# A change to a kernel

A Trainium2 kernel in raw Bass. Each change is traced through the code before it is run; then its result is given, and at the end why.

## The inputs

From the reference program:

~~~python
kernel_name = 'mk_seq_preln_d1_jaxref_r8_d3a063'
~~~

The reference program's inputs, by name, type and shape:

~~~text
L0_attn_hidden_states: float32 [16, 256, 128]
L0_attn_attn_norm_w: float32 [128]
L0_attn_Wq: float32 [128, 64]
L0_attn_Wk: float32 [128, 64]
L0_attn_Wv: float32 [128, 128]
L0_attn_Wg: float32 [128, 128]
L0_attn_Wgk1: float32 [128, 16]
L0_attn_Wgk2: float32 [16, 64]
L0_attn_bgk2: float32 [64]
L0_attn_gnorm_w: float32 [32]
L0_attn_Wo: float32 [128, 128]
L0_attn_mlp_norm_w: float32 [128]
L0_attn_W_gate: float32 [128, 352]
L0_attn_W_up: float32 [128, 352]
L0_attn_W_down: float32 [352, 128]
L0_ffn_ew: float32 [6, 3]
L0_ffn_act_w: float32 [6]
L0_ffn_We: float32 [20, 128, 128]
L0_ffn_be: float32 [20, 128]
L0_ffn_Wq: float32 [6, 128, 128]
L0_ffn_Wk: float32 [6, 128, 128]
L0_ffn_Wv: float32 [6, 128, 128]
L0_ffn_Wo: float32 [6, 128, 128]
L0_ffn_ln_g: float32 [128]
L0_ffn_ln_b: float32 [128]
~~~

## The kernel

This version passes the check below. Parts that the changes do not touch are left out, as marked.

~~~python
from contextlib import ExitStack
import numpy as np
import concourse.bass as bass
from concourse import mybir
ALU = mybir.AluOpType
ACT = mybir.ActivationFunctionType
AX_X = mybir.AxisListType.X
F32 = mybir.dt.float32
F32R = mybir.dt.float32r
BF16 = mybir.dt.bfloat16
U32 = mybir.dt.uint32
P = 128
D = 128
BATCH, T = 16, 256
TILES = BATCH * T // P
LN_EPS, RMS_EPS, FFN_LN_EPS = 1e-5, 1e-6, 1e-6
# ... lines 17 to 27 left out
NODES, MAX_PREV, EDGES = 6, 5, 20
H, DH = 8, 16
PAIRS = H // 2
KT = T // P
LIVE = 8
GROUPS = BATCH // LIVE
STEPS = NODES * LIVE * GROUPS
VW = 32
GCOL = 4
JH = H // 2
HALF = P // 2
PARTS = 3
KROWS = PARTS * DH
# ... lines 41 to 50 stand in the diff
    for c in range(NODES):
        n = min(c + 1, MAX_PREV)
        s = c - n
        out.append(dict(e=(at + n - 1, at, at + n // 2), src=(c - 1, s, s + n // 2)))
        at += n
    return out
GRAPH = graph()
# ... lines 58 to 62 left out
        self.sem, self.place, self.events = sem, place, events
    def at(self, n):
        return n * self.events + self.place
C_ID, C_CUM, C_MASK, C_MEAN, C_HEAD, C_STATE, C_SIGN, C_END = 0, 128, 256, 768, 896, 900, 1028, 1029
# ... lines 67 to 79 left out
def build(nc, a, consts, out):
    ds = bass.ds
    with ExitStack() as ctx:
# ... lines 83 to 86 left out
        bank = [ctx.enter_context(nc.psum_tensor(f"bank{n}", [P, 512], F32)) for n in range(8)]
# ... lines 88 to 90 left out
        ident = cst[:, C_ID:C_ID + P]
# ... lines 92 to 97 left out
        xall = sb("xall", [P, TILES, D])
# ... lines 99 to 109 left out
        w_fold = sb("w_fold", [P, NODES, 3, D])
        w_out = sb("w_out", [P, NODES, D])
        bcol = sb("bcol", [P, NODES, 3])
        nb5 = sb("nb5", [P, D])
        lng = sb("lng", [P, 2, D])
# ... lines 115 to 118 left out
        st = [sb(f"st{r}", [P, JH, 2 * T], F32R) for r in range(STACKS)]
        hl = [sb(f"hl{n}", [P, 4, T], F32R) for n in range(2)]
        qk = [sb(f"qk{n}", [P, 2, T])[:, :, :] for n in range(2)]
        mxp = [sb(f"mxp{n}", [P, KT, 2, MROW, JH], BF16) for n in range(2)]
        mrows = [sb(f"mrows{n}", [MCOLS, T], BF16) for n in range(2)]
# ... lines 124 to 130 stand in the diff
            def carve(*dims, rows=P):
                n = int(np.prod(dims))
                v = region[0:rows, at[0]:at[0] + n]
                at[0] += n
                assert at[0] <= UW, at[0]
                if len(dims) == 2:
                    v = v.rearrange("p (a b) -> p a b", a=dims[0])
                elif len(dims) == 3:
                    v = v.rearrange("p (a b c) -> p a b c", a=dims[0], b=dims[1])
                return v
            return carve, at
        carve, used = carver()
# ... lines 143 to 185 left out
        carve, used = carver()
# ... lines 187 to 189 left out
        wgk1T = carve(P, rows=RANK)
        wgk2 = carve(QK, rows=RANK)
        wqk = carve(2, NODES, D)
        assert used[0] <= until
        wqkv_raw = xT[:, 0:3 * NODES * D].rearrange("p (j n) -> p j n", j=3)
        wo_raw = xT[:, 18 * D:24 * D].rearrange("p (c n) -> p c n", c=NODES)
        weT = xT[:, 24 * D:30 * D].rearrange("p (b n) -> p b n", b=2)
# ... lines 197 to 213 stand in the diff
        node = carve(LIVE, NODES - 1, T)
        def names(text):
            return {n: sem(n) for n in text.split()}
        def chain(name, events):
            one, events = sem(name), events.split()
            return {e: Event(one, k + 1, len(events)) for k, e in enumerate(events)}
        L = names("x_first x_half x_in const_in wa_in gk_in wo_in mlp_in cols_in nodew_in scal_in ln_in")
        S = names("wa_ok we_t we_c fold_ps fold_ok be_t be_c "
                  "bias_w am0 eps_ok one_ok ones_ok heads_ok prep_d")
        A = names("xn_ok h_ok hT_ps hT_ok z_ps b_ps eb_ok qkp_ps qke_ok qbd_ok "
                  "v_ps v_ok g_ps eg_ok sg_ok keT_ps keT_ok kv_ps am_ok "
# ... lines 225 to 235 stand in the diff
        A.update(chain("heads", "sq_ok ms_ps msl_ok rstd_ok u_ok at_ps x2_ok ss_ok"))
        S.update(chain("gk", "gk1_t gk1_c gk_ps"))
        S.update(chain("bias", "bias_ps bias_c bo_ps bo_ok bias_f nb_b nb_ps"))
        B.update(chain("ctx", "raw_ok rawT_ps rec_ok ctxc_ok ctxT_ps ctxT_ok node_ps"))
# ... lines 240 to 243 left out
        out_d = out.rearrange("b t d -> (b t) d").rearrange("(n t p) d -> n p t d", t=KT, p=P)
        def col(v):
            return v.rearrange("(d a) -> d a", a=1)
        def slots(eng, body, prepare={}):
# ... lines 248 to 253 left out
            for n in range(ITERS - 1, ITERS + 2):
                body(*(m if m < ITERS else None for m in (n + 1, n, n - 1, n - 2)))
        class Step:
            def __init__(self, n):
                self.n = n
                self.c, self.lb = n % (NODES * LIVE) // LIVE, n % LIVE
                self.f = n // (NODES * LIVE) * LIVE + self.lb
                self.last = self.c == NODES - 1
            def nodes(self):
                whole, rest = divmod(self.n, NODES * LIVE)
                return whole * (NODES - 1) * LIVE + min(rest + 1, (NODES - 1) * LIVE)
            def uses(self, ring):
                return self.n // ring + 1
# ... lines 267 to 287 stand in the diff
            at = (bb * 2 + c // 2) * D
# ... lines 289 to 310 stand in the diff
            eng.tensor_tensor(frt[:, 0, :], frt[:, 0, :], fr, ALU.mult).then_inc(B["frd"].sem, 1)
# ... lines 312 to 329 stand in the diff
            sp.dma_start(cst[:, :], consts).then_inc(L["const_in"], 16)
            sp.dma_start(xall[:, 0:TPI, :], x_d[:, 0:TPI, :]).then_inc(L["x_first"], 16)
            sp.dma_start(cols[:, 0:1], col(a["L0_attn_attn_norm_w"])).then_inc(L["cols_in"], 16)
            sp.dma_start(cols[:, 1:2], col(a["L0_attn_mlp_norm_w"])).then_inc(L["cols_in"], 16)
            for h in range(GH):
                sp.dma_start(cols[DV * h:DV * h + DV, 2:3], col(a["L0_attn_gnorm_w"])).then_inc(L["cols_in"], 16)
            sp.dma_start(wa[:, 0:QK], a["L0_attn_Wq"]).then_inc(L["wa_in"], 16)
            sp.dma_start(wa[:, QK:2 * QK], a["L0_attn_Wk"]).then_inc(L["wa_in"], 16)
            sp.dma_start(wa[:, 2 * QK:2 * QK + D], a["L0_attn_Wv"]).then_inc(L["wa_in"], 16)
            sp.dma_start(wa[:, 2 * QK + D:], a["L0_attn_Wg"]).then_inc(L["wa_in"], 16)
            sp.dma_start(wo[:, :], a["L0_attn_Wo"]).then_inc(L["wo_in"], 16)
            sp.dma_start(wgu[:, 0, :], a["L0_attn_W_gate"]).then_inc(L["mlp_in"], 16)
            sp.dma_start(wgu[:, 1, :], a["L0_attn_W_up"]).then_inc(L["mlp_in"], 16)
            sp.dma_start(wd[:, 0:2, :], a["L0_attn_W_down"][0:256, :].rearrange("(m p) d -> p m d", p=P)).then_inc(L["mlp_in"], 16)
            sp.dma_start(wd[0:MROWS[2], 2, :], a["L0_attn_W_down"][256:MLP, :]).then_inc(L["mlp_in"], 16)
            sp.dma_start(xall[:, TPI:TILES // 2, :], x_d[:, TPI:TILES // 2, :]).then_inc(L["x_half"], 16)
            sp.dma_start(be_rows, a["L0_ffn_be"]).then_inc(L["nodew_in"], 16)
            sp.dma_start(we_raw, a["L0_ffn_We"].rearrange("e d n -> d e n")).then_inc(L["nodew_in"], 16)
# ... lines 348 to 350 left out
            sp.dma_start(wo_raw, a["L0_ffn_Wo"].rearrange("c d n -> d c n")).then_inc(L["nodew_in"], 16)
            sp.dma_start(xall[:, TILES // 2:, :], x_d[:, TILES // 2:, :]).then_inc(L["x_in"], 16)
            def stack(a):
                r, old = a.n % STACKS, at_slot(a.n, STACKS)
                if old is not None:
                    sp.wait_ge(B["x_ps"], old.n * UNITS + UNITS)
                for blk, (k, q) in enumerate(((K_HI, Q_HI), (K_HI, Q_LO), (K_LO, Q_HI))):
                    if blk == 0:
                        sp.wait_ge(B["hi_ok"], a.n + 1)
                    if blk == 1:
                        sp.wait_ge(B["lo_ok"], a.n + 1)
                    for s in range(2):
                        to = HALF * s + DH * blk
                        sp.dma_start(st[r][to:to + DH, :, :].bitcast(F32),
                                     hl[a.n % 2][HALF * s:HALF * s + HALF, k:q + 1:q - k, :].bitcast(F32))\
                            .then_inc(stacked[r], 16)
            def maxima_rows(m):
                old = at_slot(m.n, 2)
                if old is not None:
                    sp.wait_ge(B["x_ps"], old.n * UNITS + UNITS)
                else:
                    sp.wait_ge(S["ones_ok"], m.n + 1)
                sp.wait_ge(B["mt_ok"], m.n + 1)
# ... lines 374 to 386 stand in the diff
        def _(pool):
            pool.dma_start(scal[:, 0:18], a["L0_ffn_ew"].rearrange("a b -> (a b)").partition_broadcast(P)).then_inc(L["scal_in"], 16)
            pool.dma_start(scal[:, 18:24], a["L0_ffn_act_w"].partition_broadcast(P)).then_inc(L["scal_in"], 16)
            pool.dma_start(lng[:, 0, :], a["L0_ffn_ln_g"].partition_broadcast(P)).then_inc(L["ln_in"], 16)
            pool.dma_start(lng[:, 1, :], a["L0_ffn_ln_b"].partition_broadcast(P)).then_inc(L["ln_in"], 16)
# ... lines 392 to 394 left out
            for n in range(2):
                pool.memset(mst[n][:, :, :], 0.0).then_inc(S["ones_ok"], 1)
            pool.memset(ones[:, :], 1.0).then_inc(S["ones_ok"], 1)
            pool.wait_ge(L["const_in"], 16)
            pool.tensor_copy(identb[:, :], ident).then_inc(S["ones_ok"], 1)
            def first(f, i, k, j):
# ... lines 401 to 404 left out
                if i is not None:
# ... lines 406 to 408 left out
                    pool.tensor_tensor(xn, hh, xs.unsqueeze(2).to_broadcast([P, TPI, D]), ALU.mult).then_inc(A["xn_ok"], 1)
                if k is not None:
                    pool.wait_ge(A["rstd2_ok"].sem, A["rstd2_ok"].at(k))
                    pool.tensor_tensor(nn, x2, rr2.unsqueeze(2).to_broadcast([P, TPI, D]), ALU.mult).then_inc(A["n_ok"], 1)
                if k is not None:
                    tiles = xall[:, ds(TPI * k, TPI), :]
                    pool.tensor_tensor(tiles, x2, tiles, ALU.add).then_inc(A["res_ok"], 1)
            def split(a):
                to = hl[a.n % 2]
                old = at_slot(a.n, 2)
                if old is not None:
                    pool.wait_ge(stacked[old.n % STACKS], 96 * old.uses(STACKS))
                pool.wait_ge(B["qk_ok"], a.n + 1)
# ... lines 422 to 426 left out
            def split_maxima(m):
                old = at_slot(m.n, 2)
                if old is not None:
                    pool.wait_ge(B["mt_ps"], old.n + 1)
                pool.wait_ge(B["max_ok"], m.n * UNITS + UNITS)
# ... lines 432 to 437 left out
                pool.tensor_tensor(rest, flat, hi, ALU.subtract).then_inc(B["mrest_ok"], 1)
# ... lines 439 to 441 left out
                pool.tensor_tensor(low, rest, mid, ALU.subtract).then_inc(B["mlo_ok"], 1)
# ... lines 443 to 451 left out
            pool.wait_ge(A["xT_ok"], ITERS)
            for n in range(VALS):
# ... lines 454 to 473 stand in the diff
        @block.scalar
        def _(act):
# ... lines 476 to 479 left out
            act.activation(wgk1T, bank[6][0:RANK, 0:P], ACT.Copy).then_inc(S["gk1_c"].sem, 1)
            act.preload_act_table_set(LOGS)
            def first(f, i, k, j):
                if i is not None:
# ... lines 484 to 488 left out
                    act.activation(keT, bank[2][:, 0:TPI * QK].rearrange("p (t k) -> p t k", t=TPI), ACT.Copy).then_inc(A["keT_ok"], 1)
# ... lines 490 to 502 left out
                if i is not None:
                    act.wait_ge(A["g_ps"], i + 1)
                    act.activation(sg, bank[0][:, :], ACT.Tanh, scale=0.5).then_inc(A["eg_ok"], 1)
                if j is not None:
                    gate_tanh(j, 2)
                if k is not None:
# ... lines 509 to 511 left out
                    act.activation(nT, bank[5][:, :], ACT.Copy).then_inc(A["nT_ok"], 1)
                if f is not None:
                    act.wait_ge(A["hT_ps"], f + 1)
                    act.activation(hT, bank[5][:, :], ACT.Copy).then_inc(A["hT_ok"], 1)
                act.preload_act_table_set(LOGS)
                if f is not None:
                    act.wait_ge(A["za_ok"].sem, A["za_ok"].at(f))
                    act.activation(za, za, ACT.Exp).then_inc(A["e_ok"].sem, 1)
                    act.wait_ge(A["e_ok"].sem, A["e_ok"].at(f))
                    act.activation(za, za, ACT.Ln, bias=1.0).then_inc(A["l_ok"].sem, 1)
                if i is not None:
                    act.wait_ge(A["o_ps"].sem, A["o_ps"].at(i))
                    act.activation(osb, bank[0][:, :], ACT.Copy).then_inc(A["o_ok"].sem, 1)
# ... lines 525 to 528 left out
                if i is not None:
                    act.wait_ge(S["eps_ok"], 1)
                    act.wait_ge(A["ms_ps"].sem, A["ms_ps"].at(i))
                    act.activation(sq, bank[5][:, :], ACT.Ln, bias=eps_col[:, 0:1]).then_inc(A["msl_ok"].sem, 1)
                    act.wait_ge(A["msl_ok"].sem, A["msl_ok"].at(i))
                    act.activation(sq, sq, ACT.Exp, scale=-0.5).then_inc(A["rstd_ok"].sem, 1)
                if f is not None:
                    act.wait_ge(A["b_ps"], f + 1)
                    act.activation(eb, bank[1][:, :], ACT.Exp, scale=sign_col).then_inc(A["eb_ok"], 1)
                    act.wait_ge(A["v_ps"], f + 1)
                    act.activation(vsb, quads(4), ACT.Copy).then_inc(A["v_ok"], 1)
                if j is not None:
                    copy_xT(j)
            def inverse_root(v, r, n, ready, log, done, sems=A, scale=1.0):
                act.wait_ge(sems[ready].sem, sems[ready].at(n))
                act.activation(r, v, ACT.Ln, scale=scale).then_inc(sems[log].sem, 1)
                act.wait_ge(sems[log].sem, sems[log].at(n))
                act.activation(r, r, ACT.Exp, scale=-0.5).then_inc(sems[done].sem, 1)
            def copy_qk(a):
                act.wait_ge(B["qk_ps"], a.n + 1)
# ... lines 549 to 556 stand in the diff
            def gate_tanh(j, m):
                act.wait_ge(A["gate_ps"], j * MT + m + 1)
                if m == 2:
                    act.wait_ge(A["hid_ok"], j * MT + m - 1)
                act.activation(eg[0:MROWS[m], m % 2, :], bank[mlp_bank(m)][0:MROWS[m], :], ACT.Tanh, scale=0.5).then_inc(A["eg2_ok"], 1)
            def transposed_weights():
                act.wait_ge(S["be_t"], 1)
                act.activation(beT, bank[5][:, 0:EDGES], ACT.Copy).then_inc(S["be_c"], 1)
                for c in range(NODES):
                    act.wait_ge(S["we_t"], c + 1)
# ... lines 567 to 613 stand in the diff
        @block.vector
        def _(dve):
            def scale_q(c):
                return scal[:, 3 * c:3 * c + 1]
            def first(f, i, k, j):
# ... lines 619 to 626 left out
                if k is not None:
# ... lines 628 to 631 left out
                    dve.tensor_tensor(x2, quads(5), xn, ALU.add).then_inc(A["x2_ok"].sem, 1)
                if f is not None:
# ... lines 634 to 645 left out
                    dve.tensor_scalar(ve[:, 1, :], mv[:, 1, :], 1.0 + RMS_EPS, RMS_EPS * LN_EPS, ALU.mult, ALU.add).then_inc(A["ve_ok"].sem, 1)
                if k is not None:
                    dve.wait_ge(A["ss_ok"].sem, A["ss_ok"].at(k))
                    dve.tensor_scalar(ve2, ss, 1.0 / D, RMS_EPS, ALU.mult, ALU.add).then_inc(A["ve2_ok"].sem, 1)
# ... lines 650 to 733 left out
            def add_mlp(j):
                dve.wait_ge(A["y_ps"], j + 1)
                dve.wait_ge(A["res_ok"], j + 1)
                tiles = xall[:, ds(TPI * j, TPI), :]
# ... lines 738 to 764 left out
            def scores(i, t):
                dve.wait_ge(S["am0"], 1)
                dve.wait_ge(a_ps[t], i + 1)
                dve.copy_predicated(am[:, t, :], causal, bank[[4, 2][t % 2]][:, :]).then_inc(A["am_ok"], 1)
# ... lines 769 to 775 left out
            def scale_weights():
# ... lines 777 to 786 left out
                for c in range(NODES):
                    dve.wait_ge(S["fold_ps"], c + 1)
                    src = bank[3 + c % 2]
# ... lines 790 to 806 left out
            def node_biases():
                dve.wait_ge(S["bo_ps"].sem, S["bo_ps"].at(0))
                dve.tensor_tensor(bcol[:, :, 2:3], bank[7][:, 0:NODES].unsqueeze(2), scal[:, 18:24].unsqueeze(2), ALU.mult)\
# ... lines 810 to 812 left out
                dve.tensor_tensor(bcol[:, :, 2:3], bcol[:, :, 2:3], bprod[:, :, 3:4], ALU.add).then_inc(S["bias_f"].sem, 1)
                dve.wait_ge(S["bias_f"].sem, S["bias_f"].at(0))
                dve.tensor_copy(nb5w, bcol[:, NODES - 1, 2:3].to_broadcast([P, D])).then_inc(S["nb_b"].sem, 1)
# ... lines 816 to 822 stand in the diff
                    old = at_slot(s.n, 2)
# ... lines 824 to 845 stand in the diff
                dve.wait_ge(B["rec_ok"].sem, B["rec_ok"].at(d.n))
                dve.tensor_tensor(ctxc.rearrange("p t (h d) -> p (t h) d", h=H), t[:, :, 0:DH],
# ... lines 848 to 881 stand in the diff
        def _(pe):
            def mm(o, w, x, start=True, stop=True, skip=False):
                return pe.matmul(o, w, x, start=start, stop=stop, skip_group_check=skip)
            pe.wait_ge(L["const_in"], 16)
            pe.wait_ge(L["gk_in"], 48)
            pe.transpose(bank[6][0:RANK, 0:P], wgk1, ident).then_inc(S["gk1_t"].sem, 1)
            pe.wait_ge(S["gk1_c"].sem, S["gk1_c"].at(0))
            mm(bank[6][:, 128:128 + QK], wgk1T, wgk2).then_inc(S["gk_ps"].sem, 1)
            def first(f, i, k, j):
# ... lines 891 to 898 left out
                if i is not None:
                    pe.wait_ge(A["qke_ok"], i + 1)
                    mm(bank[0][:, :], wa[:, 2 * QK + D:], hT).then_inc(A["g_ps"], 1)
# ... lines 902 to 974 left out
                if f is not None:
                    mm(bank[2][:, :], wa[:, 0:2 * QK], hT).then_inc(A["qkp_ps"], 1)
# ... lines 977 to 979 left out
                if i is not None:
                    pe.wait_ge(A["sq_ok"].sem, A["sq_ok"].at(i))
                    mm(bank[5][:, :], mean_dv, sq).then_inc(A["ms_ps"].sem, 1)
# ... lines 983 to 989 left out
            def mlp_out(j):
                pe.wait_ge(A["si_ok"], j * MT + MT)
                for m in range(MT):
                    if m == MT - 1:
                        pe.wait_ge(A["hid_ok"], j * MT + MT)
                    for t in range(TPI):
                        n = mm(bank[mlp_bank(6)][:, t * P:(t + 1) * P], hid[0:MROWS[m], m, t * P:(t + 1) * P], wd[0:MROWS[m], m, :],
                               start=(m == 0 and t == 0), stop=(m == MT - 1), skip=True)
                n.then_inc(A["y_ps"], 1)
            def transpose_x1(j):
                pe.wait_ge(A["xn2_ok"], j + 1)
                for t in range(TPI):
                    n = pe.transpose(bank[mlp_bank(7)][:, t * P:(t + 1) * P], x1n[:, t, :], ident)
                n.then_inc(A["xT_ps"], 1)
            def source(s, n):
                return xT[:, s.f * T:s.f * T + T] if n < 0 else node[:, s.lb, n, :]
            def project_qk(a):
# ... lines 1007 to 1026 stand in the diff
                   qbd[:, :, t * P:(t + 1) * P]).then_inc(a_ps[t], 1)
            def gate(j, m):
                mm(bank[mlp_bank(m)][0:MROWS[m], :], wgu[:, 0, m * P:m * P + MROWS[m]], nT).then_inc(A["gate_ps"], 1)
            def up(j, m):
                mm(bank[mlp_bank(MT + m)][0:MROWS[m], :], wgu[:, 1, m * P:m * P + MROWS[m]], nT).then_inc(A["up_ps"], 1)
# ... lines 1032 to 1034 left out
            def fold_weights():
                pe.wait_ge(L["nodew_in"], 16 * 6)
                pe.transpose(bank[5][:, 0:EDGES], be_rows, ident[0:EDGES, 0:EDGES]).then_inc(S["be_t"], 1)
# ... lines 1038 to 1055 left out
            def biases():
                for c in range(NODES):
                    for j in range(3):
                        e = GRAPH[c]["e"][j]
                        k = mm(bank[6][:, 3 * c + j:3 * c + j + 1], stacked_heads(j, c), beT[:, e:e + 1])
                k.then_inc(S["bias_ps"].sem, 1)
            def node_biases():
                pe.wait_ge(S["bias_c"].sem, S["bias_c"].at(0))
                for c in range(NODES):
                    k = mm(bank[7][:, c:c + 1], wo_raw[:, c, :], bprod[:, c, 2:3])
                k.then_inc(S["bo_ps"].sem, 1)
            def last_bias():
# ... lines 1068 to 1175 stand in the diff
            node_slots(phase)
_INS = ['L0_attn_hidden_states', 'L0_attn_attn_norm_w', 'L0_attn_Wq', 'L0_attn_Wk', 'L0_attn_Wv', 'L0_attn_Wg', 'L0_attn_Wgk1',
        'L0_attn_Wgk2', 'L0_attn_bgk2', 'L0_attn_gnorm_w', 'L0_attn_Wo', 'L0_attn_mlp_norm_w', 'L0_attn_W_gate', 'L0_attn_W_up',
# ... lines 1179 to 1195 left out
~~~

## The check

Each version is built for the chip and then run in the instruction-level simulator with its race detector on. The run must end, and the outputs must be finite and agree with the reference within bounds. A version can fail by a data race, a semaphore race, a deadlock, NaN or inf, wrong values, a read of memory that it has not written, or a refusal by the build. The simulator fills memory that was never written with NaN and refuses most reads of bytes that still belong to an earlier tile.

## Change 1, to the kernel above

~~~diff
--- before.py
+++ after.py
@@ -41,10 +41,11 @@
 MROW = 3
 MCOLS = 2 * MROW * JH
 UNITS = 8
-S_AT, M_AT, V_AT, X_AT, D_AT, Z_AT = 2, 3, 3, 4, 5, 6
+S_AT, M_AT, X_AT, D_AT, Z_AT, W_AT = 2, 3, 4, 5, 6, 7
 STACKS = 5
 VALS = 3
-RING = (0, 1, 2, 3, 7)
+S_RING, X_RING = (0, 1, 2), (3, 4, 5)
+IN, OUT = 6, 7
 K_HI, K_LO, Q_HI, Q_LO = range(4)
 def graph():
     out, at = [], 0
@@ -124,7 +125,7 @@
         mst = [sb(f"mst{n}", [P, JH, T], BF16) for n in range(2)]
         ones = sb("ones", [P, P], BF16)
         identb = sb("identb", [P, P], BF16)
-        UW = 18600
+        UW = 21640
         region = sb("region", [P, UW])
         def carver():
             at = [0]
@@ -197,17 +198,18 @@
         be_rows = xT[0:EDGES, 30 * D:31 * D]
         carve, used = carver()
         vaug = [carve(KT, H * VW) for _ in range(VALS)]
-        probT = carve(KT * H, T)
+        probT = [carve(KT * H, T) for _ in range(2)]
         raw = carve(2 * T)
         rec = carve(KT * H)
         ctxc = carve(KT, D)
-        ctxT = [carve(T) for _ in range(2)]
+        ctxT = carve(T)
         mx = [carve(KT * 2 * JH) for _ in range(2)]
         mrest = carve(KT * 2 * JH)
         fy = carve(KT, D)
+        fyn = carve(KT, D)
         fst = carve(KT, 6)
-        fmv = carve(KT)
-        fsm = carve(3, KT)
+        fag = carve(KT, 2)
+        fmean = carve(KT)
         fve = carve(KT)
         fr = carve(KT)
         frt = carve(3, KT)
@@ -225,11 +227,12 @@
                   "n_ok nT_ps nT_ok gate_ps up_ps eg2_ok si_ok hid_ok y_ps res_ok x1_ok xn2_ok "
                   "xT_ps xT_ok t1_ok xa_ok")
         B = names("qk_ps v_ps2 qk_ok hi_ok lo_ok vals_ok s_ps max_ok mhi_ok mrest_ok mmid_ok mlo_ok mt_ps mt_ok x_ps exp_ok pv_ok "
-                  "node_ok vones fy_free out_stored last_stored")
+                  "node_ok vones out_ok out_stored last_stored")
         A.update(chain("ln1", "bn1 sm1 sd1 mv1 ve_ok rl ra rb rc rstd1_ok"))
         A.update(chain("rms2", "ve2_ok r2l r2a r2b r2c rstd2_ok"))
         A.update(chain("ln2", "bn2 sm2 sd2 mv2 ve3_ok r3l r3a r3b r3c rstd3_ok"))
-        B.update(chain("fin", "fin_read fbn fsm fsd fve_ok frl fra frb frc frd fr_ok fc_ok fyn_ok fg_ok fb_ok"))
+        B.update(chain("fin", "fin_read fbn fag_ok fve_ok frl fra frb frc frd fr_ok fnb_ok fyn_ok"))
+        B.update(chain("fout", "fg_ok fb_ok"))
         A.update(chain("logsig", "zb_ok za_ok e_ok l_ok gl_ok"))
         A.update(chain("state", "kvs_ok s2_ok s3_ok"))
         A.update(chain("outs", "o_ps o_ok"))
@@ -267,21 +270,12 @@
         def at_slot(t, behind):
             return Step(t - behind) if 0 <= t - behind < STEPS else None
         def node_slots(body):
-            for t in range(STEPS + Z_AT):
-                body(t, *(at_slot(t, n) for n in (0, S_AT, M_AT, X_AT, D_AT, Z_AT)))
-        def ring_place(t, k, kind, s):
-            return 16 * t + 4 * k + 2 * kind + s
-        def ring_bank(t, k, kind, s):
-            return bank[RING[ring_place(t, k, kind, s) % len(RING)]]
-        def bank_free(pe, t, k, kind, s):
-            p = ring_place(t, k, kind, s) - len(RING)
-            while p >= 0:
-                step = at_slot(p // 16, (S_AT, X_AT)[p // 2 % 2])
-                if step is not None:
-                    done = B["exp_ok"] if p // 2 % 2 else B["max_ok"]
-                    pe.wait_ge(done, step.n * UNITS + p // 4 % 4 * 2 + p % 2 + 1)
-                    return
-                p -= len(RING)
+            for t in range(STEPS + W_AT):
+                body(t, *(at_slot(t, n) for n in (0, S_AT, M_AT, X_AT, D_AT, Z_AT, W_AT)))
+        def s_bank(s, k, e):
+            return bank[S_RING[(s.n * UNITS + 2 * k + e) % len(S_RING)]]
+        def x_bank(x, k, e):
+            return bank[X_RING[(x.n * UNITS + 2 * k + e) % len(X_RING)]]
         def unit(k):
             return k // 2, k % 2
         def update(bb, c):
@@ -289,22 +283,15 @@
             return bank[[3, 1][c % 2]][0:QK, at:at + D]
         def final_norm(eng, z):
             f = z.f
-            eng.wait_ge(B["fbn"].sem, B["fbn"].at(f))
-            eng.tensor_tensor(fsm[:, 0, :], fst[:, :, 1], fst[:, :, 4], ALU.add)
-            eng.tensor_tensor(fsm[:, 1, :], fst[:, :, 1], fst[:, :, 4], ALU.subtract)
-            eng.tensor_tensor(fsm[:, 2, :], fst[:, :, 2], fst[:, :, 5], ALU.add).then_inc(B["fsm"].sem, 1)
-            eng.wait_ge(B["fsm"].sem, B["fsm"].at(f))
-            eng.tensor_tensor(fsm[:, 1, :], fsm[:, 1, :], fsm[:, 1, :], ALU.mult)
-            eng.tensor_scalar(fmv, fsm[:, 0, :], 0.5, None, ALU.mult)
-            eng.tensor_scalar(fsm[:, 2, :], fsm[:, 2, :], 4.0 / D, 4.0 * FFN_LN_EPS, ALU.mult, ALU.add).then_inc(B["fsd"].sem, 1)
-            eng.wait_ge(B["fsd"].sem, B["fsd"].at(f))
-            eng.tensor_tensor(fve, fsm[:, 2, :], fsm[:, 1, :], ALU.add).then_inc(B["fve_ok"].sem, 1)
+            eng.wait_ge(B["fag_ok"].sem, B["fag_ok"].at(f))
+            eng.tensor_scalar(fmean, fag[:, :, 0], -1.0, None, ALU.mult)
+            eng.tensor_scalar(fve, fag[:, :, 1], 1.0, FFN_LN_EPS, ALU.mult, ALU.add).then_inc(B["fve_ok"].sem, 1)
         def final_root(eng, z):
             f = z.f
             eng.wait_ge(B["fra"].sem, B["fra"].at(f))
             eng.tensor_tensor(frt[:, 0, :], fr, fr, ALU.mult)
             eng.tensor_scalar(frt[:, 1, :], fr, 1.5, None, ALU.mult)
-            eng.tensor_scalar(frt[:, 2, :], fve, -0.125, None, ALU.mult).then_inc(B["frb"].sem, 1)
+            eng.tensor_scalar(frt[:, 2, :], fve, -0.5, None, ALU.mult).then_inc(B["frb"].sem, 1)
             eng.wait_ge(B["frb"].sem, B["frb"].at(f))
             eng.tensor_tensor(frt[:, 0, :], frt[:, 0, :], frt[:, 2, :], ALU.mult).then_inc(B["frc"].sem, 1)
             eng.wait_ge(B["frc"].sem, B["frc"].at(f))
@@ -312,18 +299,16 @@
             eng.wait_ge(B["frd"].sem, B["frd"].at(f))
             eng.tensor_tensor(fr, frt[:, 0, :], frt[:, 1, :], ALU.add).then_inc(B["fr_ok"].sem, 1)
             eng.wait_ge(B["fr_ok"].sem, B["fr_ok"].at(f))
-            eng.tensor_tensor(fy, fy, fmv.unsqueeze(2).to_broadcast([P, KT, D]), ALU.subtract).then_inc(B["fc_ok"].sem, 1)
-            eng.wait_ge(B["fc_ok"].sem, B["fc_ok"].at(f))
-            eng.tensor_tensor(fy, fy, fr.unsqueeze(2).to_broadcast([P, KT, D]), ALU.mult).then_inc(B["fyn_ok"].sem, 1)
-        def final_scale(eng, z):
-            f = z.f
+            eng.tensor_tensor(fmean, fmean, fr, ALU.mult).then_inc(B["fnb_ok"].sem, 1)
+        def final_scale(eng, w):
+            f = w.f
             tiles = xall[:, ds(f * KT, KT), :]
             eng.wait_ge(B["fyn_ok"].sem, B["fyn_ok"].at(f))
-            eng.tensor_tensor(fy, fy, lng[:, 0:1, :].to_broadcast([P, KT, D]), ALU.mult).then_inc(B["fg_ok"].sem, 1)
+            eng.tensor_tensor(fyn, fyn, lng[:, 0:1, :].to_broadcast([P, KT, D]), ALU.mult).then_inc(B["fg_ok"].sem, 1)
             eng.wait_ge(B["fg_ok"].sem, B["fg_ok"].at(f))
-            eng.tensor_tensor(fy, fy, lng[:, 1:2, :].to_broadcast([P, KT, D]), ALU.add).then_inc(B["fb_ok"].sem, 1)
+            eng.tensor_tensor(fyn, fyn, lng[:, 1:2, :].to_broadcast([P, KT, D]), ALU.add).then_inc(B["fb_ok"].sem, 1)
             eng.wait_ge(B["fb_ok"].sem, B["fb_ok"].at(f))
-            eng.tensor_tensor(tiles, fy, tiles, ALU.add).then_inc(B["fy_free"], 1)
+            eng.tensor_tensor(tiles, fyn, tiles, ALU.add).then_inc(B["out_ok"], 1)
         block = ctx.enter_context(nc.Block())
         @block.sync
         def _(sp):
@@ -374,13 +359,13 @@
                 for s in range(2):
                     of = s * MROW * JH
                     sp.dma_start(mst[m.n % 2][HALF * s:HALF * s + MROW, :, :], mrows[m.n % 2][of:of + MROW * JH, :]).then_inc(m_in[m.n % 2], 16)
-            def phase(t, a, s, m, x, d, z):
+            def phase(t, a, s, m, x, d, z, w):
                 if m is not None:
                     maxima_rows(m)
                 if a is not None:
                     stack(a)
             node_slots(phase)
-            sp.wait_ge(B["fy_free"], BATCH + 1)
+            sp.wait_ge(B["out_ok"], BATCH)
             sp.dma_start(out_d[BATCH - 1], xall[:, (BATCH - 1) * KT:BATCH * KT, :]).then_inc(B["last_stored"], 16)
             sp.wait_ge(B["last_stored"], 16)
         @block.gpsimd
@@ -454,20 +439,19 @@
                 v = vaug[n].rearrange("p k (h w) -> p k h w", w=VW)
                 pool.memset(v[:, :, :, DH + 1:], 0.0)
                 pool.memset(v[:, :, :, DH:DH + 1], 1.0).then_inc(B["vones"], 1)
-            pool.memset(fy, 0.0).then_inc(B["fy_free"], 1)
-            def phase(t, a, s, m, x, d, z):
+            def phase(t, a, s, m, x, d, z, w):
                 if m is not None:
                     split_maxima(m)
+                if w is not None and w.last and w.n < STEPS - 1:
+                    final_scale(pool, w)
+                    pool.wait_ge(B["out_ok"], w.f + 1)
+                    pool.dma_start(out_d[w.f], xall[:, w.f * KT:w.f * KT + KT, :]).then_inc(B["out_stored"], 16)
                 here = z is not None and z.last and z.n < STEPS - 1
                 if here:
                     final_norm(pool, z)
+                    final_root(pool, z)
                 if a is not None:
                     split(a)
-                if here:
-                    final_root(pool, z)
-                    final_scale(pool, z)
-                    pool.wait_ge(B["fy_free"], z.f + 2)
-                    pool.dma_start(out_d[z.f], xall[:, z.f * KT:z.f * KT + KT, :]).then_inc(B["out_stored"], 16)
             pool.wait_ge(L["ln_in"], 32)
             node_slots(phase)
             pool.wait_ge(B["out_stored"], 16 * (BATCH - 1))
@@ -549,8 +533,8 @@
                 old = at_slot(a.n, 2)
                 if old is not None:
                     act.wait_ge(B["lo_ok"], old.n + 1)
-                act.activation(qk[a.n % 2][:, 0, :], bank[6][:, 0:T], ACT.Identity, bias=bcol[:, a.c, 1:2])
-                act.activation(qk[a.n % 2][:, 1, :], bank[6][:, T:2 * T], ACT.Identity, bias=bcol[:, a.c, 0:1]).then_inc(B["qk_ok"], 1)
+                act.activation(qk[a.n % 2][:, 0, :], bank[IN][:, 0:T], ACT.Identity, bias=bcol[:, a.c, 1:2])
+                act.activation(qk[a.n % 2][:, 1, :], bank[IN][:, T:2 * T], ACT.Identity, bias=bcol[:, a.c, 0:1]).then_inc(B["qk_ok"], 1)
             def copy_xT(j):
                 act.wait_ge(A["xT_ps"], j + 1)
                 act.activation(xT[:, ds(j * TOK, TOK)], bank[mlp_bank(7)][:, :], ACT.Copy).then_inc(A["xT_ok"], 1)
@@ -567,47 +551,55 @@
                     if c >= 2:
                         act.wait_ge(S["fold_ps"], c - 1)
                     act.activation(weT[:, c % 2, :], bank[6 + c % 2][:, 0:3 * D], ACT.Copy).then_inc(S["we_c"], 1)
-            def exps(t, x, k):
+            def exps(x, k):
                 g, kt = unit(k)
-                for s in range(2):
-                    u = x.n * UNITS + 2 * k + s
+                for e in range(2):
+                    u = x.n * UNITS + 2 * k + e
                     act.wait_ge(B["x_ps"], u + 1)
-                    if x.n > 0 and kt == 0 and s == 0:
-                        act.wait_ge(B["pv_ok"], 2 * (x.n - 1) + g + 1)
-                    to = probT[:, kt * H:kt * H + H, :].rearrange("p (j s) q -> p j s q", s=2)[:, 2 * g:2 * g + 2, s, :]
-                    act.activation(to, ring_bank(t, k, 1, s)[:, :].rearrange("p (j q) -> p j q", j=2), ACT.Exp).then_inc(B["exp_ok"], 1)
+                    if x.n > 1 and k == 0 and e == 0:
+                        act.wait_ge(B["pv_ok"], x.n - 1)
+                    to = probT[x.n % 2][:, kt * H:kt * H + H, :].rearrange("p (j s) q -> p j s q", s=2)[:, 2 * g:2 * g + 2, e, :]
+                    act.activation(to, x_bank(x, k, e)[:, :].rearrange("p (j q) -> p j q", j=2), ACT.Exp).then_inc(B["exp_ok"], 1)
             def copy_node(z):
                 act.wait_ge(B["node_ps"].sem, B["node_ps"].at(z.n))
-                act.activation(node[:, z.lb, z.c, :], bank[4 + z.n % 2][:, T:2 * T], ACT.Identity, bias=bcol[:, z.c, 2:3])\
+                act.activation(node[:, z.lb, z.c, :], bank[OUT][:, T:2 * T], ACT.Identity, bias=bcol[:, z.c, 2:3])\
                     .then_inc(B["node_ok"], 1)
             def copy_vals(m):
                 act.wait_ge(B["v_ps2"], m.n + 1)
                 if m.n < VALS:
                     act.wait_ge(B["vones"], m.n + 1)
                 v = vaug[m.n % VALS].rearrange("p k (h w) -> p k h w", w=VW)
-                act.activation(v[:, :, :, 0:DH], bank[6][:, 0:T].rearrange("p (k h d) -> p k h d", k=KT, h=H), ACT.Copy).then_inc(B["vals_ok"], 1)
+                act.activation(v[:, :, :, 0:DH], bank[IN][:, 0:T].rearrange("p (k h d) -> p k h d", k=KT, h=H), ACT.Copy).then_inc(B["vals_ok"], 1)
             def copy_ctxT(d):
                 act.wait_ge(B["ctxT_ps"].sem, B["ctxT_ps"].at(d.n))
-                act.activation(ctxT[d.n % 2], bank[4 + d.n % 2][:, 0:T], ACT.Copy).then_inc(B["ctxT_ok"].sem, 1)
-            def phase(t, a, s, m, x, d, z):
-                if x is not None:
-                    exps(t, x, 0)
+                act.activation(ctxT, bank[OUT][:, 0:T], ACT.Copy).then_inc(B["ctxT_ok"].sem, 1)
+            def final_rows(z):
+                act.wait_ge(B["fnb_ok"].sem, B["fnb_ok"].at(z.f))
+                if z.f > 0:
+                    act.wait_ge(B["out_ok"], z.f)
+                for t in range(KT):
+                    n = act.activation(fyn[:, t, :], fy[:, t, :], ACT.Identity, scale=fr[:, t:t + 1], bias=fmean[:, t:t + 1])
+                n.then_inc(B["fyn_ok"].sem, 1)
+            def phase(t, a, s, m, x, d, z, w):
                 if z is not None and not z.last:
                     copy_node(z)
+                if x is not None:
+                    exps(x, 0)
+                    exps(x, 1)
+                if z is not None and z.last:
+                    inverse_root(fve, fr, z.f, "fve_ok", "frl", "fra", B)
                 if a is not None:
                     copy_qk(a)
                 if x is not None:
-                    exps(t, x, 1)
+                    exps(x, 2)
+                if d is not None:
+                    copy_ctxT(d)
                 if m is not None:
                     copy_vals(m)
                 if x is not None:
-                    exps(t, x, 2)
+                    exps(x, 3)
                 if z is not None and z.last:
-                    inverse_root(fve, fr, z.f, "fve_ok", "frl", "fra", B, 0.25)
-                if d is not None:
-                    copy_ctxT(d)
-                if x is not None:
-                    exps(t, x, 3)
+                    final_rows(z)
             slots(act, first)
             act.preload_act_table_set(LOGS)
             node_slots(phase)
@@ -816,7 +808,7 @@
             def last_bias():
                 dve.wait_ge(S["nb_ps"].sem, S["nb_ps"].at(0))
                 dve.tensor_copy(nb5[:, :], bank[6][:, 256:256 + D]).then_inc(S["prep_d"], 1)
-            def maxes(t, s, k):
+            def maxes(s, k):
                 qt, g = unit(k)
                 for e in range(2):
                     dve.wait_ge(B["s_ps"], s.n * UNITS + 2 * k + e + 1)
@@ -824,22 +816,22 @@
                     if old is not None and k == 0 and e == 0:
                         dve.wait_ge(B["mlo_ok"], old.n + 1)
                     to = (qt * 2 + e) * JH + 2 * g
-                    dve.tensor_reduce(mx[s.n % 2][:, to:to + 2], ring_bank(t, k, 0, e)[:, :].rearrange("p (j k) -> p j k", j=2), AX_X, ALU.max,
+                    dve.tensor_reduce(mx[s.n % 2][:, to:to + 2], s_bank(s, k, e)[:, :].rearrange("p (j k) -> p j k", j=2), AX_X, ALU.max,
                                       negate=True).then_inc(B["max_ok"], 1)
             def copy_raw(d):
-                dve.wait_ge(B["pv_ok"], 2 * d.n + 2)
+                dve.wait_ge(B["pv_ok"], d.n + 1)
                 if d.n > 0:
                     dve.wait_ge(B["rawT_ps"].sem, B["rawT_ps"].at(d.n - 1))
-                dve.tensor_copy(raw, bank[4 + d.n % 2][:, :]).then_inc(B["raw_ok"].sem, 1)
+                dve.tensor_copy(raw, bank[OUT][:, :]).then_inc(B["raw_ok"].sem, 1)
             def copy_rows(m):
                 dve.wait_ge(B["mt_ps"], m.n + 1)
                 old = at_slot(m.n, 2)
                 if old is not None:
                     dve.wait_ge(m_in[old.n % 2], 32 * old.uses(2))
-                dve.tensor_copy(mrows[m.n % 2][:, :], bank[4 + (m.n + 1) % 2][0:MCOLS, 0:P].bitcast(BF16)).then_inc(B["mt_ok"], 1)
+                dve.tensor_copy(mrows[m.n % 2][:, :], bank[IN][0:MCOLS, 0:P].bitcast(BF16)).then_inc(B["mt_ok"], 1)
             def normalise(d):
                 dve.wait_ge(B["rawT_ps"].sem, B["rawT_ps"].at(d.n))
-                t = bank[4 + d.n % 2][:, :].rearrange("p (a w) -> p a w", w=VW)
+                t = bank[OUT][:, :].rearrange("p (a w) -> p a w", w=VW)
                 dve.reciprocal(rec, t[:, :, DH]).then_inc(B["rec_ok"].sem, 1)
                 if d.n > 0:
                     dve.wait_ge(B["ctxT_ps"].sem, B["ctxT_ps"].at(d.n - 1))
@@ -848,34 +840,39 @@
                                   rec.unsqueeze(2).to_broadcast([P, KT * H, DH]), ALU.mult).then_inc(B["ctxc_ok"].sem, 1)
             def final_sum(z):
                 dve.wait_ge(B["node_ps"].sem, B["node_ps"].at(z.n))
-                dve.wait_ge(B["fy_free"], z.f + 1)
-                dve.tensor_tensor(fy, bank[4 + z.n % 2][:, T:2 * T].rearrange("p (t d) -> p t d", t=KT),
+                if z.f > 0:
+                    dve.wait_ge(B["fyn_ok"].sem, B["fyn_ok"].at(z.f - 1))
+                dve.tensor_tensor(fy, bank[OUT][:, T:2 * T].rearrange("p (t d) -> p t d", t=KT),
                                   nb5[:, :].unsqueeze(1).to_broadcast([P, KT, D]), ALU.add).then_inc(B["fin_read"].sem, 1)
                 dve.wait_ge(B["fin_read"].sem, B["fin_read"].at(z.f))
                 for t in range(KT):
                     k = dve.bn_stats(fst[:, t, :], fy[:, t, :])
                 k.then_inc(B["fbn"].sem, 1)
-            def phase(t, a, s, m, x, d, z):
+                dve.wait_ge(B["fbn"].sem, B["fbn"].at(z.f))
+                for t in range(KT):
+                    k = dve.bn_aggr(fag[:, t, :], fst[:, t, :])
+                k.then_inc(B["fag_ok"].sem, 1)
+            def phase(t, a, s, m, x, d, z, w):
                 if s is not None:
-                    maxes(t, s, 0)
+                    maxes(s, 0)
                 if z is not None and z.last:
                     final_sum(z)
                     if z.n == STEPS - 1:
-                        dve.wait_ge(L["ln_in"], 32)
                         final_norm(dve, z)
                         final_root(dve, z)
-                        final_scale(dve, z)
-                if d is not None:
-                    copy_raw(d)
+                if w is not None and w.n == STEPS - 1:
+                    dve.wait_ge(L["ln_in"], 32)
+                    final_scale(dve, w)
                 if s is not None:
-                    maxes(t, s, 1)
+                    maxes(s, 1)
                 if m is not None:
                     copy_rows(m)
                 if d is not None:
+                    copy_raw(d)
                     normalise(d)
                 if s is not None:
-                    maxes(t, s, 2)
-                    maxes(t, s, 3)
+                    maxes(s, 2)
+                    maxes(s, 3)
             slots(dve, first, {0: biases, 1: node_biases, 2: last_bias})
             node_slots(phase)
         @block.tensor
@@ -1007,20 +1004,23 @@
                 g = GRAPH[a.c]["src"]
                 if a.c > 0:
                     pe.wait_ge(B["node_ok"], Step(a.n - LIVE).nodes())
+                m = at_slot(a.n, M_AT)
                 if a.n > 0:
                     pe.wait_ge(B["qk_ok"], a.n)
-                old = at_slot(a.n, M_AT)
-                if old is not None:
-                    pe.wait_ge(B["vals_ok"], old.n)
-                mm(bank[6][:, 0:T], w_fold[:, a.c, 1, :], source(a, g[1]))
-                mm(bank[6][:, T:2 * T], w_fold[:, a.c, 0, :], source(a, g[0])).then_inc(B["qk_ps"], 1)
+                if m is not None:
+                    pe.wait_ge(B["mt_ok"], m.n + 1)
+                    if m.n > 0:
+                        pe.wait_ge(B["vals_ok"], m.n)
+                mm(bank[IN][:, 0:T], w_fold[:, a.c, 1, :], source(a, g[1]))
+                mm(bank[IN][:, T:2 * T], w_fold[:, a.c, 0, :], source(a, g[0])).then_inc(B["qk_ps"], 1)
             def project_v(m, a):
                 if a is not None:
                     pe.wait_ge(B["qk_ok"], a.n + 1)
-                elif m.n > 0:
+                else:
+                    pe.wait_ge(B["mt_ok"], m.n + 1)
                     pe.wait_ge(B["vals_ok"], m.n)
                 for kt in range(KT):
-                    k = mm(bank[6][:, kt * P:(kt + 1) * P], source(m, GRAPH[m.c]["src"][2])[:, kt * P:(kt + 1) * P], w_fold[:, m.c, 2, :])
+                    k = mm(bank[IN][:, kt * P:(kt + 1) * P], source(m, GRAPH[m.c]["src"][2])[:, kt * P:(kt + 1) * P], w_fold[:, m.c, 2, :])
                 k.then_inc(B["v_ps2"], 1)
             def heads_scores(i, t):
                 mm(bank[[4, 2][t % 2]][:, :].rearrange("p (h c) -> p h c", h=GH), ke[:, t * P:(t + 1) * P],
@@ -1068,108 +1068,114 @@
                 pe.wait_ge(S["nb_b"].sem, S["nb_b"].at(0))
                 mm(bank[6][:, 256:256 + D], nb5w, ident).then_inc(S["nb_ps"].sem, 1)
                 pe.wait_ge(S["prep_d"], 1)
-            def scores(t, s, k):
+            def scores(s, k):
                 qt, g = unit(k)
                 r = s.n % STACKS
                 if k == 0:
                     pe.wait_ge(stacked[r], 96 * s.uses(STACKS))
                 for e in range(2):
-                    bank_free(pe, t, k, 0, e)
+                    before = s.n * UNITS + 2 * k + e - len(S_RING)
+                    if before >= 0:
+                        pe.wait_ge(B["max_ok"], before + 1)
                 for n in range(2):
                     for e in range(2):
                         rows, j = slice(HALF * e, HALF * e + KROWS), 2 * g + n
-                        i = mm(ring_bank(t, k, 0, e)[:, n * T:n * T + T], st[r][rows, j, T + qt * P:T + qt * P + P], st[r][rows, j, 0:T])
+                        i = mm(s_bank(s, k, e)[:, n * T:n * T + T], st[r][rows, j, T + qt * P:T + qt * P + P], st[r][rows, j, 0:T])
                         if n == 1:
                             i.then_inc(B["s_ps"], 1)
-            def weights(t, x, k):
+            def weights(x, k):
                 g, kt = unit(k)
                 r = x.n % STACKS
                 if k == 0:
                     pe.wait_ge(m_in[x.n % 2], 32 * x.uses(2))
                 for e in range(2):
                     rows = slice(HALF * e, HALF * e + HALF)
-                    bank_free(pe, t, k, 1, e)
-                    mm(ring_bank(t, k, 1, e)[:, :].rearrange("p (j q) -> p j q", j=2), ones[rows, :], mst[x.n % 2][rows, 2 * g:2 * g + 2, :], stop=False, skip=True)
+                    before = x.n * UNITS + 2 * k + e - len(X_RING)
+                    if before >= 0:
+                        pe.wait_ge(B["exp_ok"], before + 1)
+                    mm(x_bank(x, k, e)[:, :].rearrange("p (j q) -> p j q", j=2), ones[rows, :], mst[x.n % 2][rows, 2 * g:2 * g + 2, :], stop=False, skip=True)
                 for n in range(2):
                     for e in range(2):
                         rows, j = slice(HALF * e, HALF * e + KROWS), 2 * g + n
-                        i = mm(ring_bank(t, k, 1, e)[:, n * T:n * T + T], st[r][rows, j, kt * P:kt * P + P], st[r][rows, j, T:2 * T],
+                        i = mm(x_bank(x, k, e)[:, n * T:n * T + T], st[r][rows, j, kt * P:kt * P + P], st[r][rows, j, T:2 * T],
                                start=False, skip=True)
                         if n == 1:
                             i.then_inc(B["x_ps"], 1)
             def transpose_maxima(m):
                 pe.wait_ge(B["mlo_ok"], m.n + 1)
-                out_free(m.n - 1)
-                to = bank[4 + (m.n + 1) % 2][0:MCOLS, 0:P].bitcast(BF16)
+                if m.n > 0:
+                    pe.wait_ge(B["vals_ok"], m.n)
+                else:
+                    pe.wait_ge(B["qk_ok"], M_AT)
+                to = bank[IN][0:MCOLS, 0:P].bitcast(BF16)
                 for qt in range(KT):
                     k = pe.transpose(to[:, qt * P:qt * P + P], mxp[m.n % 2][:, qt, :, :, :].rearrange("p s a j -> p (s a j)"), identb[:, :])
                 k.then_inc(B["mt_ps"], 1)
-            def out_free(n):
-                if n >= 2:
-                    old = Step(n - 2)
+            def pv(d):
+                pe.wait_ge(B["exp_ok"], d.n * UNITS + UNITS)
+                pe.wait_ge(B["vals_ok"], d.n + 1)
+                if d.n > 0:
+                    old = Step(d.n - 1)
                     if old.last:
                         pe.wait_ge(B["fin_read"].sem, B["fin_read"].at(old.f))
                     else:
                         pe.wait_ge(B["node_ok"], old.nodes())
-            def pv(x, g):
-                pe.wait_ge(B["exp_ok"], x.n * UNITS + 4 * (g + 1))
-                if g == 0:
-                    pe.wait_ge(B["vals_ok"], x.n + 1)
-                    out_free(x.n)
-                    if x.n + 1 < STEPS:
-                        pe.wait_ge(B["mt_ok"], x.n + 2)
-                for kt in range(KT):
-                    for j in range(GCOL):
-                        h = g * GCOL + j
-                        k = mm(bank[4 + x.n % 2][32 * j:32 * j + 32, g * T:(g + 1) * T], vaug[x.n % VALS][:, kt, VW * h:VW * h + VW],
-                               probT[:, kt * H + h, :], start=(kt == 0), stop=(kt == KT - 1), skip=True)
+                for g in range(2):
+                    for kt in range(KT):
+                        for j in range(GCOL):
+                            h = g * GCOL + j
+                            k = mm(bank[OUT][32 * j:32 * j + 32, g * T:(g + 1) * T], vaug[d.n % VALS][:, kt, VW * h:VW * h + VW],
+                                   probT[d.n % 2][:, kt * H + h, :], start=(kt == 0), stop=(kt == KT - 1), skip=True)
                 k.then_inc(B["pv_ok"], 1)
             def transpose_raw(d):
                 pe.wait_ge(B["raw_ok"].sem, B["raw_ok"].at(d.n))
                 for qt in range(KT):
                     for g in range(2):
                         to = (qt * 2 + g) * P
-                        k = pe.transpose(bank[4 + d.n % 2][:, to:to + P], raw[:, g * T + qt * P:g * T + (qt + 1) * P], ident)
+                        k = pe.transpose(bank[OUT][:, to:to + P], raw[:, g * T + qt * P:g * T + (qt + 1) * P], ident)
                 k.then_inc(B["rawT_ps"].sem, 1)
             def transpose_ctx(d):
                 pe.wait_ge(B["ctxc_ok"].sem, B["ctxc_ok"].at(d.n))
                 for qt in range(KT):
-                    k = pe.transpose(bank[4 + d.n % 2][:, qt * P:(qt + 1) * P], ctxc[:, qt, :], ident)
+                    k = pe.transpose(bank[OUT][:, qt * P:(qt + 1) * P], ctxc[:, qt, :], ident)
                 k.then_inc(B["ctxT_ps"].sem, 1)
             def project(d):
-                to, prev, ctx_n = bank[4 + d.n % 2], source(d, GRAPH[d.c]["src"][0]), ctxT[d.n % 2]
+                to, prev = bank[OUT], source(d, GRAPH[d.c]["src"][0])
                 pe.wait_ge(B["ctxT_ok"].sem, B["ctxT_ok"].at(d.n))
                 if not d.last:
                     mm(to[:, T:2 * T], w_res[:, d.c, :], prev, stop=False)
-                    mm(to[:, T:2 * T], w_out[:, d.c, :], ctx_n, start=False).then_inc(B["node_ps"].sem, 1)
+                    mm(to[:, T:2 * T], w_out[:, d.c, :], ctxT, start=False).then_inc(B["node_ps"].sem, 1)
                 else:
                     for t in range(KT):
                         r, o = slice(t * P, (t + 1) * P), slice(T + t * P, T + (t + 1) * P)
                         mm(to[:, o], prev[:, r], w_res[:, d.c, :], stop=False)
-                        k = mm(to[:, o], ctx_n[:, r], w_out[:, d.c, :], start=False)
+                        k = mm(to[:, o], ctxT[:, r], w_out[:, d.c, :], start=False)
                     k.then_inc(B["node_ps"].sem, 1)
-            def phase(t, a, s, m, x, d, z):
-                for k in range(4):
+            def phase(t, a, s, m, x, d, z, w):
+                for k in range(2):
                     if s is not None:
-                        scores(t, s, k)
+                        scores(s, k)
                     if x is not None:
-                        weights(t, x, k)
-                    if k == 0 and d is not None:
-                        pv(d, 1)
-                    if k == 0 and a is not None:
-                        project_qk(a)
-                    if k == 1 and m is not None:
-                        transpose_maxima(m)
-                    if k == 1 and d is not None:
-                        transpose_raw(d)
-                    if k == 1 and m is not None:
-                        project_v(m, a)
-                    if k == 2 and x is not None:
-                        pv(x, 0)
-                    if k == 2 and d is not None:
-                        transpose_ctx(d)
-                    if k == 3 and d is not None:
-                        project(d)
+                        weights(x, k)
+                if m is not None:
+                    transpose_maxima(m)
+                if d is not None:
+                    pv(d)
+                if a is not None:
+                    project_qk(a)
+                if d is not None:
+                    transpose_raw(d)
+                for k in range(2, 4):
+                    if x is not None:
+                        weights(x, k)
+                    if s is not None:
+                        scores(s, k)
+                if d is not None:
+                    transpose_ctx(d)
+                if m is not None:
+                    project_v(m, a)
+                if d is not None:
+                    project(d)
             slots(pe, first, {0: biases, 1: node_biases, 2: last_bias})
             pe.wait_ge(A["xT_ok"], ITERS)
             pe.wait_ge(S["ones_ok"], 4)
~~~

### Trace

1. Hunks in order.
- Constants: `W_AT = 7` added, `V_AT` removed, one ring of five banks becomes `S_RING` 0-2 and `X_RING` 3-5, with `IN` = 6 and `OUT` = 7.
- `UW` goes from 18600 to 21640.
- Carve: `probT` doubled, `ctxT` single, `fyn`, `fag`, `fmean` new, `fmv`, `fsm` gone.
- Semaphores: `out_ok` replaces `fy_free`; `fin` has 12 events, `fout` has 2.
- `node_slots` and the bank helpers; `bank_free` removed.
- `final_norm`, `final_root`, `final_scale` rewritten around `bn_aggr`.
- SP: the wait before the last store becomes `out_ok >= BATCH`.
- Pool: `final_scale` moves to slot w, the `fy` memset goes, `split` comes after the root.
- ACT: `exps`, `copy_node`, `copy_ctxT`, `final_rows`, new phase order.
- DVE: `maxes`, `copy_raw`, `copy_rows`, `final_sum`, phase order.
- PE: all node helpers, phase order.

2. Does the carve fit? Floats: vaug 3·512 = 1536, probT 2·4096 = 8192, raw 512, rec 16, ctxc 256, ctxT 256, mx 32, mrest 16, fy 256, fyn 256, fst 12, fag 4, fmean, fve and fr 6, frt 6, node 8·5·256 = 10240. The sum is 21596, and `assert at[0] <= UW` holds with 44 spare. The region grows by 12160 bytes per partition. Printed tiles: xall 16384, w_fold 9216, w_out 3072, st 5·8192 = 40960, hl 8192, qk 4096, mst 4096, region 86560, cst 4116. With the smaller printed ones this is near 179 KB, against the roughly 208 KiB the Trainium skill's SBUF page gives as usable. xT (at least 4096 tokens, 16384 bytes if fp32) and the weights come on top, near 206 KB of 212992 bytes. Their declarations are left out, so the total cannot be formed; it stays a residual risk.

3. Scores ring. `s_bank` uses (8n+2k+e)%3 and the wait is for `max_ok >= u-3+1`. For n=0: units 0,1,2 do not wait, unit 3 waits 1, unit 7 waits 5. For n=1, unit 8 waits `max_ok` 6. The index runs on over steps, so the waited unit is exactly the last user of the bank. `s_ps` rises e=0 then e=1 at n==1, matching `2*k+e+1`. X ring is identical with `exp_ok`. The first `weights` matmul covers 512 columns with start, and later ones use `start=False`, so the written bits are right.

4. Can PE, ACT and DVE lock in a middle phase, t=50 (a=50, s=48, m=47, x=46, d=45, z=44, w=43)? PE `scores(s,1)` unit 3 needs max unit 0: DVE `maxes(s,0)` is first. `weights(x,1)` needs exp unit 0: ACT `copy_node` (if any) needs `node_ps` of 44, from phase 49. Then `transpose_maxima(47)` needs `mlo_ok` 48, first on Pool, whose `max_ok` came from phase 49. `pv(45)` needs `exp_ok` of 45 (phase 49) and `fin_read` of step 44, which DVE issues after `maxes(s,0)`. `project_qk` needs `mt_ok` 48: DVE reaches `copy_rows` after `maxes(s,1)`, whose scores are already issued. These all move forward.

5. Second half of the phase. `transpose_raw` needs `copy_raw`, next on DVE. `scores(s,3)` unit 7 needs max unit 4, which follows `normalise`; that needs only `rawT_ps`, already issued. `weights(x,3)` needs exp units 3 and 4; ACT reaches `exps(x,2)` after `copy_qk`. `copy_ctxT` needs `transpose_ctx`, which asks nothing of later ACT work. `copy_vals` needs `project_v`, which needs `qk_ok`, already given; then `project` needs `ctxT_ok`. No cycle.

6. ACT's `inverse_root` stands before `copy_qk`, and Pool's `split` after `final_root`. Could those block one another? Pool at t=50: `split_maxima`, `final_scale(43)` needing `fyn_ok` from phase 49, `final_norm(44)` needing `fag_ok` from DVE, `final_root` needing `fra` from ACT. ACT gets there after `exps(x,1)`, with no need of `split(50)`; its `copy_qk` wants `lo_ok` of 48 only. It resolves.

7. Bank `IN`: transposed maxima, then qk, then values. The transpose waits `vals_ok >= m.n`, and `project_v(m-1)` had itself waited for qk of that phase. For m=0 it waits `qk_ok >= 3`, with exactly a=0,1,2 issued. `project_qk` waits `mt_ok`. `project_v` waits `qk_ok >= a.n+1`; in the tail (t=96, m=93) it waits `mt_ok >= 94` and `vals_ok >= 93`. Every reader is covered.

8. Bank `OUT`: `pv(d)` waits `node_ok >= old.nodes()` or `fin_read` of d-1. For old=40, f=0, `fin_read.at(0)`; for old=48, nodes() = 41, the first write of the second group. Raw, normalised and ctxT reads are each followed by a waited event. `project` starts a group that clears the written bits, but columns 0:T were already copied, and no open sum exists. Within `pv`, the g=1 starts clear bits of g=0 only after g=0 has both kt terms.

9. Buffers. `probT[x%2]` is rewritten after `pv_ok >= x.n-1`, meaning steps 0..x-2; it is raised once per step. `vaug[m%3]` was last read by pv(m-3); in phase m+3 ACT's x is m-1, so it already waited `pv_ok >= m-2`. Single `ctxT`: `ctxT_ps(d)` follows pv(d), which waited for the output of d-1. `st` ring 5: `stack(a)` waits `x_ps` of a-5, issued in phase t-1.

10. Final norm arithmetic. The old code formed 4·(var+eps), logged it with 0.25 and used -0.125. The new one takes the variance from `bn_aggr`, adds eps, uses scale 1 and -0.5: the Newton term 1.5r - 0.5·v·r³ is unchanged. `fmean` = -mean·r as bias, fr as scale, gives (y-mean)·r. Every new operand is SBUF fp32, [P,1] for scale and bias; `fst[:, t, :]` is one 6-wide record.

11. Order of the `fin` chain: `final_sum(z)` waits `fyn_ok` of f-1 before `fin_read`, so events of two f never mix, and fy, fag, fr, fmean are protected by it. `fyn` is rewritten only after `out_ok >= z.f`, given by `final_scale(w)` of f-1, earlier in Pool's same phase. All of `fy` is written before reading, so the dropped memset costs nothing.

12. Tail. At t=101, z=95: DVE runs norm and root itself, other DVE slots empty; ACT's `final_rows` waits `out_ok >= 15`, from Pool with w=94. At t=102 DVE runs `final_scale` for f=15, making 16. SP waits 16, and the removed memset's increment matches the dropped +1. `out_stored` reaches 240 = 16·15.

13. First use of banks 0-7 and of the moved region tiles follows PE's `xT_ok >= ITERS`, and ACT, DVE and Pool writes there come behind data from PE or each other. The first phase's carves are left out.

14. Weighing: no cycle, unordered access or wrong term was found. The riskiest new access is the single `OUT` bank being rewritten each step, closed by the `node_ok`/`fin_read` wait in `pv`; the risk left is SBUF space. The forecast is a pass.

Verdict before the run: it passes the check (chance of passing: 83 in 100).

### Result

The version passed the check. It also gave the right result on a Trainium2 chip.

## Why change 1 passed

A near version failed with a semaphore race:

~~~text
SemaphoreRace: Pool (I-2086) waits for semaphore $186 fin >= 13, which can be met by DVE (I-8309) (incremented it to 13) and also by Pool (I-2084) (incremented it to 14): on hardware the wait may pass after either.
~~~

From that version to this one:

~~~diff
--- before.py
+++ after.py
@@ -232,5 +232,6 @@
         A.update(chain("rms2", "ve2_ok r2l r2a r2b r2c rstd2_ok"))
         A.update(chain("ln2", "bn2 sm2 sd2 mv2 ve3_ok r3l r3a r3b r3c rstd3_ok"))
-        B.update(chain("fin", "fin_read fbn fag_ok fve_ok frl fra frb frc frd fr_ok fnb_ok fyn_ok fg_ok fb_ok"))
+        B.update(chain("fin", "fin_read fbn fag_ok fve_ok frl fra frb frc frd fr_ok fnb_ok fyn_ok"))
+        B.update(chain("fout", "fg_ok fb_ok"))
         A.update(chain("logsig", "zb_ok za_ok e_ok l_ok gl_ok"))
         A.update(chain("state", "kvs_ok s2_ok s3_ok"))
~~~

The easiest place to break is the move of `final_scale` to slot w, one phase after its norm. DVE's `final_sum` for f now waits, besides `node_ps`, only for `fyn_ok` of f-1, so it can run beside Pool's `final_scale` of f-1. In the near version `fg_ok` and `fb_ok` were events 13 and 14 of `fin`. After `fyn_ok` at 12, either Pool's `fg_ok` or DVE's `fin_read` of f=1 could make 13. Pool's wait for 13 could then be met by DVE before the scaling had finished, which is what the message reports for I-2086, I-8309 and I-2084.

Here `fin` has 12 events and ends with `fyn_ok`, so DVE's wait is for the full count 12·f before it adds the next. `B.update(chain("fout", "fg_ok fb_ok"))` leaves `fout` to `final_scale` alone: Pool takes it to 30. DVE's 31 comes after `fyn_ok` of f=15, which ACT gives only after `out_ok` 15, raised behind Pool's last `fb_ok` wait.

The earlier kernel kept one chain safely because DVE waited for `fy_free`, raised after all its events. The deciding rule, that a wait must not be met by different unordered increments, comes from the message.

The trace in hindsight. The forecast was right. Step 11 decided it: `final_sum` waits for `fyn_ok` of f-1, the last event of the 12-event `fin`. It never said why `fg_ok` and `fb_ok` had to leave that chain, nor followed `fout` from Pool to DVE, though step 1 lists it.

Two steps are false in a detail. Step 5 says `normalise` needs only `rawT_ps`, but it also waits for `ctxT_ps` of d-1, raised a phase earlier, so still no cycle forms. Step 11 says `out_ok` for f-1 is given "earlier in Pool's same phase". For f=8, z=88 falls in t=94, while `final_scale` of f=7 (w=47) ran in t=54; the order still holds.

Step 2's carve recounts to 21596. Its SBUF total near 206 KB rested on left-out declarations, and the successful build settles that doubt. Step 13 also leaned on unseen carves; the pass reports no fault there.

To carry over. When part of a counted event chain is moved a phase later and another engine may start the next round meanwhile, check that the next round's first increment is ordered after the chain's last event, by a wait for it or for something raised behind it, and that any moved events which that increment is not ordered after count on a semaphore of their own.
